# A change to a kernel

A Trainium2 kernel in raw Bass. Each change is traced through the code before it is run; then its result is given, and at the end why.

## The inputs

The reference program's inputs, by name, type and shape:

~~~text
x: float32 [4, 1024, 256]
ctx_768: float32 [4, 77, 192]
mask_BxS2_bf1: bool [4, 77]
L0_xattn_Wq: float32 [256, 256]
L0_xattn_bq: float32 [256]
L0_xattn_Wk: float32 [192, 256]
L0_xattn_bk: float32 [256]
L0_xattn_Wv: float32 [192, 256]
L0_xattn_bv: float32 [256]
L0_xattn_Wo: float32 [256, 256]
L0_xattn_bo: float32 [256]
L0_ffn_w_gate: float32 [768, 256]
L0_ffn_w_up: float32 [768, 256]
L0_ffn_w_down: float32 [256, 768]
L1_xattn_g_norm: float32 [256]
L1_xattn_null_kv: float32 [2, 64]
L1_xattn_Wq: float32 [256, 1024]
L1_xattn_Wkv: float32 [192, 2048]
L1_xattn_Wout: float32 [1024, 256]
L1_xattn_g_out: float32 [256]
L1_ffn_W: float32 [8, 256, 256]
L1_ffn_b: float32 [8, 256]
L1_ffn_Wg: float32 [8, 256]
L1_ffn_bg: float32 [8]
~~~

## The kernel

This version passes the check below. Parts that the changes do not touch are left out, as marked.

~~~python
from contextlib import ExitStack
import concourse.bass as bass
from concourse import mybir
from concourse.alu_op_type import AluOpType as ALU
F32 = mybir.dt.float32
F32R = mybir.dt.float32r
I16 = mybir.dt.int16
U16 = mybir.dt.uint16
U8 = mybir.dt.uint8
ACT = mybir.ActivationFunctionType
AX = mybir.AxisListType
RMAX = bass.bass_isa.ReduceOp.max
P = 128
B, SEQ, D = 4, 1024, 256
NKEY, CD = 77, 192
H = 16
NT = B * SEQ // P
TPB = SEQ // P
KT = D // P
CK = CD // 96
CP = CD // CK
KP = 80
QW = 4 * KP
SW = H * KP
# ... lines 25 to 31 left out
NE = 8
# ... lines 33 to 38 left out
class At:
    def __init__(self, t0, i=None):
        self.t0, self.i = t0, i
# ... lines 42 to 66 left out
class Slots:
    def __init__(self, order, place):
        self.banks, self.last, held = {}, {}, {}
        for n, x in enumerate(order):
            b = place(n, x[0], x[2])
            self.banks[x], self.last[x] = b, held.get(b)
            held[b] = x
    def bank(self, kind, t, k=0):
        return self.banks[kind, t.t0, k]
    def before(self, kind, t, k=0):
        last = self.last[kind, t.t0, k]
        return last and (last[0], t + (last[1] - t.t0), last[2])
def program(nc, x, ctx_kv, mask, w, out):
    stack = ExitStack()
    with stack:
        _program(nc, stack, x, ctx_kv, mask, w, out)
class Sems:
    def __init__(self, nc):
        self.nc, self.stack, self.nums = nc, ExitStack(), []
    def __call__(self, name):
        handle = self.stack.enter_context(self.nc.semaphore(name))
# ... lines 88 to 97 left out
def _program(nc, stack, x, ctx_kv, mask, w, out):
    sem = Sems(nc)
    def sbuf(st, name, shape, dt=F32):
        return st.enter_context(nc.sbuf_tensor(name, shape, dt))
    xs = sbuf(stack, "xs", [P, NT * D])
    ident = sbuf(stack, "ident", [P, P])
    mhalf = sbuf(stack, "mhalf", [P, 1])
# ... lines 105 to 107 left out
    cscr = nc.dram_tensor("context_scratch", (CP, CK * B * KP), F32, kind="Internal").ap()
    def xt(t):
        return xs[:, bass.ds(t.n * D, D)] if t.i is not None else xs[:, t.t0 * D:(t.t0 + 1) * D]
    def col(a, t, n=1):
        return a[:, bass.ds(t.n * n, n)] if t.i is not None else a[:, t.t0 * n:t.t0 * n + n]
    s_early, s_vw = stack.enter_context(nc.semaphore("early")), stack.enter_context(nc.semaphore("vw"))
    vscr = nc.dram_tensor("vw_scratch", (H, KP, B * D), F32, kind="Internal").ap()
    early = Early(nc, nc.sbuf_base, s_early, w, cscr)
    prep, until_ffn = ExitStack(), ExitStack()
    s_id = sem("s_id")
    ffnw = FfnWeights(nc, until_ffn, prep, sem, sbuf, ident)
# ... lines 119 to 126 left out
    s_x = [sem(f"s_x{b}") for b in range(B)]
    s_small = sem("s_small")
    s_ctx = sem("s_ctx")
    s_tbl = sem("s_tbl")
    s_cT = sem("s_cT")
    s_cTe = sem("s_cTe")
    s_k0 = sem("s_k0")
    s_k0e = sem("s_k0e")
    s_v0 = sem("s_v0")
    s_v0e = sem("s_v0e")
    with prep as st:
# ... lines 138 to 151 left out
        with nc.Block() as block:
            @block.sync
            def _(sp):
# ... lines 155 to 158 left out
                sp.dma_start(bv0[:], w["bv"].partition_broadcast(P)).then_inc(s_ctx, 16)
# ... lines 160 to 167 left out
            def _(act):
# ... lines 169 to 171 left out
                act.dma_start(bo0[:], w["bo"].partition_broadcast(P)).then_inc(s_small, 16)
# ... lines 173 to 177 left out
            def _(pool):
                pool.memset(ident[:], 0.0).then_inc(s_id, 1)
                pool.memset(mhalf[:], -0.5).then_inc(s_id, 1)
# ... lines 181 to 273 left out
    attention0(nc, sem, sbuf, xt, col, dict(
        s_x=s_x, ident=ident, mhalf=mhalf, wq=wq0, bq=bq0, wo=wo0, bo=bo0, keys=keys0, vals=vals0,
        hmean=hmean, hrstd=hrstd, hamax=hamax))
    att0.close()
    old, sem = sem, Sems(nc)
    ffn(nc, sem, old, sbuf, xs, dict(fw, ident=ident, hmean=hmean, hrstd=hrstd, hamax=hamax, early=early))
    until_ffn.close()
# ... lines 281 to 288 stand in the diff
        self.base = -(-base // 32) * 32 + self.keys
        self.s, self.w, self.cscr, self.end = s_early, w, cscr, self.base
        self.wkv = self.place(nc, "wkv", [CP, CK, 2 * H * D1])
        self.wq = self.place(nc, "wq1", [P, KT, H * D1])
        self.wo = self.place(nc, "wo1", [P, H * D1 // P, D])
        self.ctxT = self.place(nc, "ctxTb", [CP, CK, B, KP])
        self.gsc = self.place(nc, "gsc", [P, KT])
# ... lines 296 to 301 stand in the diff
    def place(self, nc, name, shape, dt=F32):
        t = nc.alloc_sbuf_tensor_at(name, shape, dt, offset=self.end)
        size = 1 if dt == U8 else 4
        for n in shape[1:]:
            size *= n
        self.end += -(-size // 32) * 32
        return t
    def load(self, sp):
        w = self.w
        sp.dma_start(self.wq[:], w["L1_xattn_Wq"].rearrange("(k p) n -> p k n", p=P)).then_inc(self.s, 16)
        sp.dma_start(self.ctxT[:].rearrange("p c b k -> p (c b k)"), self.cscr).then_inc(self.s, 16)
        sp.dma_start(self.wkv[:], w["L1_xattn_Wkv"].rearrange("(k p) n -> p k n", p=CP)).then_inc(self.s, 16)
        sp.dma_start(self.m8[:], w["mask_BxS2_bf1"].rearrange("b k -> (b k)").partition_broadcast(P)
                     .rearrange("p (b k) -> p b k", b=B)).then_inc(self.s, 16)
        for half in (slice(0, D1), slice(D1, P)):
            sp.dma_start(self.nk[half, :], w["L1_xattn_null_kv"][0].rearrange("(d a) -> d a", a=1)).then_inc(self.s, 16)
            sp.dma_start(self.nv[half, :], w["L1_xattn_null_kv"][1].rearrange("(d a) -> d a", a=1)).then_inc(self.s, 16)
        sp.dma_start(self.gsc[:], w["L1_xattn_g_norm"].rearrange("(k p) -> p k", p=P),
                     allow_slow_non_contiguous=True).then_inc(self.s, 16)
        sp.dma_start(self.wo[:], w["L1_xattn_Wout"].rearrange("(k p) n -> p k n", p=P)).then_inc(self.s, 16)
        sp.dma_start(self.gout[:], w["L1_xattn_g_out"].partition_broadcast(P)).then_inc(self.s, 16)
def prepare1(nc, st, sem, retired, sbuf, c):
    OD = H * D1
    NM = OD // P
    def s(name):
        return sem("p1_" + name)
# ... lines 328 to 334 stand in the diff
    nneg = sbuf(st, "nneg", [P, B])
    early = c["early"]
    assert nc.sbuf_base <= early.base
    sbuf(st, "early_fence", [P, (early.end - nc.sbuf_base + 31) // 4])
    wkv, wq, wo, ctxT, gsc = early.wkv, early.wq, early.wo, early.ctxT, early.gsc
    nk, nv, m8, gout = early.nk, early.nv, early.m8, early.gout
    with ExitStack() as tp:
# ... lines 342 to 349 left out
        KB, VB, AB, WB = pb[0], pb[1], pb[2:6], pb[6:8]
# ... lines 351 to 357 left out
        with nc.Block() as block:
            @block.sync
            def _(sp):
                retired.clear(sp)
                for m in range(NM):
                    sp.wait_ge(s_We, 4 * m + 4)
                    sp.dma_start(c["vscr"][2 * m:2 * m + 2].rearrange("h k n -> k h n"),
# ... lines 365 to 375 stand in the diff
                pool.memset(nve[:], 0.0).then_inc(s_const, 1)
                pool.wait_ge(s_const, 2)
                pool.memset(nve[:, :, NKEY:NKEY + 1], 1.0).then_inc(s_const, 1)
# ... lines 379 to 384 left out
            def _(pe):
                pe.wait_ge(early.s, early.count)
                for m in range(NM // 2):
                    if m >= 2:
                        pe.wait_ge(s_wTe, m - 1)
                    for n in range(2):
                        for k in range(KT):
                            last = pe.transpose(WB[m % 2][:, (2 * n + k) * P:(2 * n + k + 1) * P],
                                                wq[:, k, (2 * m + n) * P:(2 * m + n + 1) * P], c["ident"][:])
                    last.then_inc(s_wT, 1)
                for kind, n in order:
                    if kind in "kv":
                        bank, first, s_full, s_free = (KB, 0, s_k, s_km) if kind == "k" else (VB, OD, s_v, s_vm)
                        if n >= 1:
                            pe.wait_ge(s_free, n)
                        for k in range(CK):
                            last = pe.matmul(bank[:, 0:B * KP], wkv[:, k, first + n * P:first + (n + 1) * P],
# ... lines 402 to 427 left out
            def _(act):
                act.wait_ge(early.s, early.count)
                act.mul(gsc[:], gsc[:], D1 ** -0.5).then_inc(s_Ah, 1)
                for m in range(NM // 2):
                    act.wait_ge(s_wT, m + 1)
                    act.copy(wqT[:, 2 * m:2 * m + 2, :].rearrange("p m n -> p (m n)"), WB[m % 2][:]).then_inc(s_wTe, 1)
                for kind, n in order:
                    if kind == "a":
# ... lines 436 to 439 left out
                        act.activation(keysh[:, :, k, h * KP:(h + 1) * KP],
                                       AB[n % 4][:, 0:B * KP].rearrange("p (b k) -> p b k", b=B), ACT.Copy,
                                       scale=gsc[:, k:k + 1]).then_inc(s_Ah, 1)
                    elif kind == "w":
# ... lines 444 to 447 left out
                        for hh in range(2):
                            act.copy(stage[:, m % 2, hh, half * 2 * D:(half + 1) * 2 * D], WB[hh][0:KP, :]).then_inc(s_We, 1)
            @block.vector
            def _(dve):
                dve.wait_ge(early.s, early.count)
# ... lines 453 to 456 left out
                dve.tensor_reduce(nneg[:], mb[:, :, 0:NKEY], AX.X, ALU.add).then_inc(s_nv, 1)
# ... lines 458 to 461 left out
                dve.tensor_scalar(nneg[:], nneg[:], float(-NKEY), None, ALU.add).then_inc(s_nv, 1)
                dve.wait_ge(s_nv, 6)
                for kind, n in order:
# ... lines 465 to 479 left out
                    elif kind == "a":
# ... lines 481 to 483 left out
                        hi = keysh[:, :, k, h * KP:(h + 1) * KP]
                        dve.scalar_tensor_tensor(keysl[:, :, k, h * KP:(h + 1) * KP],
                                                 AB[n % 4][:, 0:B * KP].rearrange("p (b k) -> p b k", b=B),
# ... lines 487 to 493 stand in the diff
    E0 = D0 + 1
    def s(name):
        return sem("a0_" + name)
    s_stat, s_aggr, s_veps, s_rstd, s_xn = s("stat"), s("aggr"), s("veps"), s("rstd"), s("xn")
    s_xT, s_xTe, s_q, s_qe, s_S = s("xT"), s("xTe"), s("q"), s("qe"), s("S")
    s_mx, s_clip, s_sh, s_P = s("mx"), s("clip"), s("sh"), s("P")
    s_PT, s_PTe, s_PV, s_rec, s_O = s("PT"), s("PTe"), s("PV"), s("rec"), s("O")
    s_oT, s_oTe, s_y, s_xb, s_x1 = s("oT"), s("oTe"), s("y"), s("xb"), s("x1")
    s_st2, s_ag2, s_ve2, s_rs2, s_h, s_am = s("st2"), s("ag2"), s("ve2"), s("rs2"), s("h"), s("am")
    LO, HI, FIRST, LAST = 3, 26, -5, NT + 1
    with ExitStack() as st:
        ps = [st.enter_context(nc.psum_tensor(f"a0_ps{i}", [P, 512], F32)) for i in range(8)]
        S, R, X, PV, M = ps[0:2], ps[2:5], ps[5], ps[6], ps[7]
# ... lines 507 to 514 left out
        U = [sbuf(st, f"a0_U{i}", [P, SW]) for i in range(2)]
# ... lines 516 to 525 left out
        with nc.Block() as block:
            @block.tensor
            def _(pe):
                def scores(a, g):
                    if a.t0 >= 1 or g >= 2:
                        pe.wait_ge(s_clip, a.of(lambda n: 4 * n + g - 1))
                    pe.matmul(S[sb[g]][:, 0:QW], qT[a.p][:, g // 2, :],
                              c["keys"][:].rearrange("p b m h k -> p (b m h k)")[
                                  :, bass.ds(a.batch * (KT * 8 * KP) + g * QW, QW)],
                              start=True, stop=True).then_inc(s_S, 1)
                def probs_T(t, k):
# ... lines 537 to 540 left out
                    for n, j in enumerate(PTS[k]):
                        last = pe.transpose(R[k][:, n * P:(n + 1) * P], U[t.p][:, j * P:(j + 1) * P], c["ident"][:])
                    last.then_inc(s_PT, 1)
                def body(t):
# ... lines 545 to 553 left out
                    if new.ok():
# ... lines 555 to 559 left out
                        for k in range(KT):
                            last = pe.transpose(X[:, k * P:(k + 1) * P], xn[new.p][:, k * P:(k + 1) * P],
                                                c["ident"][:])
# ... lines 563 to 589 left out
                    if old.ok():
# ... lines 591 to 598 left out
                        last.then_inc(s_y, 1)
# ... lines 600 to 615 left out
            def _(act):
                def body(t):
# ... lines 618 to 625 left out
                    if new.ok():
# ... lines 627 to 629 left out
                        act.copy(xnT[new.p][:].rearrange("p k n -> p (k n)"), X[:, 0:D]).then_inc(s_xTe, 1)
                    if old.ok():
                        if old.t0 >= 2:
                            act.wait_ge(s_y, old.of(lambda n: n - 1))
                        act.wait_ge(s_oT, old.of(lambda n: n + 1))
                        act.copy(oT[old.p][:].rearrange("p k n -> p (k n)"), X[:, 0:D]).then_inc(s_oTe, 1)
# ... lines 636 to 653 left out
            def _(pool):
                def rsqrt(t, ve, rs, s_ve, s_rs):
                    pool.wait_ge(s_ve, t.of(lambda n: n + 1))
                    pool.tensor_tensor(rs[:, t.p:t.p + 1], ve[:, t.p:t.p + 1], c["mhalf"][:],
                                       ALU.pow).then_inc(s_rs, 1)
                def body(t):
# ... lines 660 to 669 left out
                    if t.ok():
                        pool.wait_ge(s_xn, t.of(lambda n: n + 1))
                        pool.tensor_tensor(xt(t), xt(t), c["bo"][:], ALU.add).then_inc(s_xb, 1)
# ... lines 673 to 677 left out
            def _(dve):
                def body(t):
# ... lines 680 to 701 left out
                    if old.ok():
                        dve.wait_ge(s_y, old.of(lambda n: n + 1))
                        dve.wait_ge(s_xb, old.of(lambda n: n + 1))
                        dve.tensor_tensor(xt(old), M[:, 0:D], xt(old), ALU.add).then_inc(s_x1, 1)
                    if b.ok():
# ... lines 707 to 711 left out
                        dve.tensor_scalar(xn[b.p][:], xt(b), xag[:, b.p, 0:1], xrs[:, b.p:b.p + 1],
                                          ALU.subtract, ALU.mult).then_inc(s_xn, 1)
                    if old.ok():
                        if not b.ok():
                            dve.wait_ge(s_x1, old.of(lambda n: n + 1))
                        dve.bn_stats(st2[:, old.p, :], xt(old)).then_inc(s_st2, 1)
                    if new.ok():
                        dve.bn_stats(stats[:, new.p, :], xt(new)).then_inc(s_stat, 1)
                    if done.ok():
                        dve.wait_ge(s_am, done.of(lambda n: n + 1))
                        dve.wait_ge(s_rs2, done.of(lambda n: n + 1))
                        dve.tensor_scalar(col(c["hamax"], done), amx[:, done.p:done.p + 1], yrs[:, done.p:done.p + 1],
                                          None, ALU.mult)
                        dve.tensor_copy(col(c["hrstd"], done), yrs[:, done.p:done.p + 1])
# ... lines 726 to 747 left out
                    if old.ok():
# ... lines 749 to 751 left out
                        dve.tensor_scalar(hb[:, old.p, :], xt(old), yag[:, old.p, 0:1], None,
                                          ALU.subtract).then_inc(s_h, 1)
                        dve.tensor_copy(col(c["hmean"], old), yag[:, old.p, 0:1])
                        dve.wait_ge(s_h, old.of(lambda n: n + 1))
# ... lines 756 to 764 left out
def attention1(nc, sem, sbuf, xt, c):
    PTS = [range(0, 4), range(4, 8), range(8, 10)]
    sb = [0, 1, 2, 0]
    def s(name):
        return sem("a1_" + name)
    s_stat, s_aggr, s_veps, s_rstd, s_xn = s("stat"), s("aggr"), s("veps"), s("rstd"), s("xn")
    s_xT, s_xTe, s_xl, s_S, s_mx, s_U, s_P = s("xT"), s("xTe"), s("xl"), s("S"), s("mx"), s("U"), s("P")
# ... lines 772 to 778 stand in the diff
        S, R, X, Y = ps[0:3], ps[3:6], ps[6], ps[7]
        stats = sbuf(st, "a1_stats", [P, 2, 6])
        xag = sbuf(st, "a1_xag", [P, 2, 2])
# ... lines 782 to 787 left out
        U = [sbuf(st, f"a1_U{i}", [P, SW]) for i in range(2)]
# ... lines 789 to 791 left out
        rc = [sbuf(st, f"a1_rc{i}", [P, H]) for i in range(2)]
        st2 = sbuf(st, "a1_st2", [P, 2, 6])
        yag = sbuf(st, "a1_yag", [P, 2, 2])
# ... lines 795 to 810 stand in the diff
                    if g == 3:
                        pe.wait_ge(s_U, a.of(lambda n: 4 * n + 1))
                    elif a.t0 >= 1:
                        pe.wait_ge(s_U, a.of(lambda n: 4 * n - 4 + (4 if g == 0 else g + 1)))
                    n = 0
                    for x_, k_ in ((xnT, "keysh"), (xnl, "keysh"), (xnT, "keysl")):
                        for k in range(KT):
                            last = pe.matmul(
                                S[sb[g]][:, 0:QW], x_[a.p][:, k, :],
                                c[k_][:].rearrange("p b m n -> p (b m n)")[
                                    :, bass.ds(a.batch * (KT * SW) + k * SW + g * QW, QW)],
# ... lines 822 to 824 left out
                def probs_T(t, k):
# ... lines 826 to 829 left out
                    for n, j in enumerate(PTS[k]):
                        last = pe.transpose(R[k][:, n * P:(n + 1) * P], U[t.p][:, j * P:(j + 1) * P], c["ident"][:])
                    last.then_inc(s_PT, 1)
                def body(t):
# ... lines 834 to 843 left out
                    if new.ok():
# ... lines 845 to 847 left out
                        for k in range(KT):
                            last = pe.transpose(X[:, k * P:(k + 1) * P], xn[new.p][:, k * P:(k + 1) * P],
                                                c["ident"][:])
                        last.then_inc(s_xT, 1)
                    if nxt.ok():
# ... lines 853 to 858 stand in the diff
                            pe.wait_ge(s_y2, t.of(lambda n: n))
                        for k, js in enumerate(PTS):
                            pe.wait_ge(s_PTe, t.of(lambda n: 3 * n + k + 1))
                            for j in js:
                                last = pe.matmul(
                                    Y[:, 0:D], PTs[t.p][:, j, :],
                                    c["VW"][:].rearrange("p b j d -> p (b j d)")[
                                        :, bass.ds(t.batch % 2 * (NJ * D) + j * D, D)],
                                    start=(j == 0), stop=(j == NJ - 1))
                        last.then_inc(s_y, 1)
                pipeline(pe, body, FIRST, LAST, LO, HI)
            @block.scalar
            def _(act):
                def body(t):
                    if t.ok():
                        if t.t0 >= 2:
                            act.wait_ge(s_y, t.of(lambda n: n - 1))
                        for k, js in enumerate(PTS):
                            act.wait_ge(s_PT, t.of(lambda n: 3 * n + k + 1))
                            act.copy(PTs[t.p][:, js[0]:js[-1] + 1, :].rearrange("p j n -> p (j n)"),
                                     R[k][:, 0:len(js) * P]).then_inc(s_PTe, 1)
                    a = t + 3
                    if a.ok():
# ... lines 882 to 884 left out
                        act.copy(xnT[a.p][:].rearrange("p k n -> p (k n)"), X[:, 0:D]).then_inc(s_xTe, 1)
                    a = t + -1
                    if a.ok():
                        act.wait_ge(s_y, a.of(lambda n: n + 1))
# ... lines 889 to 894 stand in the diff
                        act.activation(U[a.p][:], U[a.p][:], ACT.Exp).then_inc(s_P, 1)
                pipeline(act, body, FIRST, LAST, LO, HI)
            @block.gpsimd
            def _(pool):
                def rsqrt(t, ve, rs, s_ve, s_rs):
                    pool.wait_ge(s_ve, t.of(lambda n: n + 1))
                    pool.tensor_tensor(rs[:, t.p:t.p + 1], ve[:, t.p:t.p + 1], c["mhalf"][:],
                                       ALU.pow).then_inc(s_rs, 1)
                def body(t):
# ... lines 904 to 915 left out
                    if a.ok():
                        pool.wait_ge(s_h, a.of(lambda n: n + 1))
                        pool.tensor_tensor(yb[a.p][:], yb[a.p][:], c["gout"][:], ALU.mult).then_inc(s_yg, 1)
                        pool.wait_ge(s_yg, a.of(lambda n: n + 1))
                        pool.tensor_tensor(xt(a), xt(a), yb[a.p][:], ALU.add).then_inc(s_x1, 1)
                pipeline(pool, body, FIRST, LAST, LO, HI)
            @block.vector
            def _(dve):
                def remainder(a):
# ... lines 925 to 927 left out
                    dve.tensor_tensor(xnl[a.p][:].rearrange("p k n -> p (k n)"), X[:, 0:D],
                                      xnT[a.p][:].rearrange("p k n -> p (k n)").bitcast(F32),
                                      ALU.subtract).then_inc(s_xl, 1)
                def sums(a):
# ... lines 932 to 934 left out
                    dve.scalar_tensor_tensor(den[a.p][:], heads(U[a.p])[:, :, NKEY],
                                             c["nneg"][:, bass.ds(a.batch, 1)], sm[a.p][:],
# ... lines 937 to 939 left out
                def body(t):
# ... lines 941 to 943 left out
                    def quad(g):
                        return S[sb[g]][:, 0:QW].rearrange("p (h k) -> p h k", k=KP)
# ... lines 946 to 949 left out
                    def shift(g):
# ... lines 951 to 955 left out
                        dve.tensor_tensor(U[a.p][:, g * QW:(g + 1) * QW].rearrange("p (h k) -> p h k", k=KP),
                                          quad(g), mx[a.p][:, 4 * g:4 * g + 4].unsqueeze(2).broadcast_to([P, 4, KP]),
                                          ALU.subtract).then_inc(s_U, 1)
# ... lines 959 to 969 left out
                    if b.ok():
                        dve.wait_ge(s_rstd, b.of(lambda n: n + 1))
                        if b.t0 >= 2:
# ... lines 973 to 978 stand in the diff
                        dve.bn_stats(st2[:, old.p, :], yb[old.p][:]).then_inc(s_st2, 1)
                    if new.ok():
                        dve.bn_stats(stats[:, new.p, :], xt(new)).then_inc(s_stat, 1)
# ... lines 982 to 985 left out
                    if done.ok():
                        dve.wait_ge(s_rs2, done.of(lambda n: n + 1))
                        dve.tensor_scalar(yb[done.p][:], yb[done.p][:], yag[:, done.p, 0:1], yrs[:, done.p:done.p + 1],
                                          ALU.subtract, ALU.mult).then_inc(s_h, 1)
# ... lines 990 to 997 left out
                    if new.ok():
                        dve.wait_ge(s_aggr, new.of(lambda n: n + 1))
# ... lines 1000 to 1005 stand in the diff
        self.wTl = sbuf(keep, "wTl", [P, 2, KT, FI], F32R)
        self.dTh = sbuf(keep, "dTh", [P, FI // P, D], F32R)
        self.dTl = sbuf(keep, "dTl", [P, FI // P, D], F32R)
        self.ident, self.temp, self.nc, self.sbuf = ident, temp, nc, sbuf
        self.s_w = [sem(f"fw_in{i}") for i in range(3)]
        self.s_wb, self.s_q, self.s_f, self.s_wd = sem("fw_b"), sem("fw_q"), sem("fw_f"), sem("fw_d")
        self.s_wT, self.s_wh, self.s_wl = sem("fw_T"), sem("fw_h"), sem("fw_l")
    def scratch(self):
        nc, temp, sbuf = self.nc, self.temp, self.sbuf
        self.raw = [sbuf(temp, f"f_raw{i}", [P, 2 * FI]) for i in range(3)]
# ... lines 1016 to 1019 left out
        self.R = [temp.enter_context(nc.psum_tensor(f"fw_ps{i}", [P, 512], F32)) for i in range(4)]
    def blocks(self, n):
        i, m = n // 3, 2 * (n % 3)
        if i < 2:
            return [self.raw[i][:, (m + a) * D + k * P:(m + a) * D + (k + 1) * P]
                    for k in range(KT) for a in range(2)]
        return [self.raw[2][:, o * FI + (m + a) * P:o * FI + (m + a + 1) * P] for a in range(2) for o in range(2)]
    def part(self, n, high):
        i, m = n // 3, 2 * (n % 3)
        if i < 2:
            return (self.wTh if high else self.wTl)[:, i, :, m * P:(m + 2) * P]
        return (self.dTh if high else self.dTl)[:, m:m + 2, :]
    def bank(self, n):
        return self.R[n % 4][:].rearrange("p (k n) -> p k n", k=2)
    def load(self, sp, w):
        for i, n in enumerate(("L0_ffn_w_up", "L0_ffn_w_gate", "L0_ffn_w_down")):
            sp.dma_start(self.raw[i][:].rearrange("p (m n) -> p m n", n=w[n].shape[1]),
                         w[n].rearrange("(m p) n -> p m n", p=P)).then_inc(self.s_w[i], 16)
    def quantise(self, dve):
        for i in range(3):
            wa, wr = self.wa[:, i, :], self.wr[:, i, :]
            dve.wait_ge(self.s_w[i], 16)
            blk = self.raw[i][:].rearrange("p (b k) -> p b k", k=32)
# ... lines 1043 to 1050 left out
    def to_float(self, act):
        for i in range(3):
            act.wait_ge(self.s_q, i + 1)
            act.copy(self.raw[i][:], self.wq[:, i, :]).then_inc(self.s_f, 1)
    def dequantise(self, pool):
        for i in range(3):
            pool.wait_ge(self.s_f, i + 1)
            blk = self.raw[i][:].rearrange("p (b k) -> p b k", k=32)
            pool.tensor_tensor(blk, blk, self.wa[:, i, :].unsqueeze(2).broadcast_to([P, self.NB, 32]),
                               ALU.mult).then_inc(self.s_wd, 1)
    def transpose(self, pe):
        for n in range(9):
            pe.wait_ge(self.s_wd, n // 3 + 1)
            if n >= 4:
                pe.wait_ge(self.s_wl, n - 3)
            for j, src in enumerate(self.blocks(n)):
                last = pe.transpose(self.R[n % 4][:, j * P:(j + 1) * P], src, self.ident[:])
            last.then_inc(self.s_wT, 1)
    def high(self, act):
        for n in range(9):
            act.wait_ge(self.s_wT, n + 1)
            act.copy(self.part(n, True), self.bank(n)).then_inc(self.s_wh, 1)
    def remainder(self, dve):
        for n in range(9):
            dve.wait_ge(self.s_wh, n + 1)
            dve.tensor_tensor(self.part(n, False), self.bank(n), self.part(n, True).bitcast(F32),
                              ALU.subtract).then_inc(self.s_wl, 1)
def ffn(nc, sem, retired, sbuf, xs, c):
# ... lines 1079 to 1085 left out
    def s(n):
        return sem("f_" + n)
# ... lines 1088 to 1095 left out
    with ExitStack() as st:
# ... lines 1097 to 1104 left out
        ps = [st.enter_context(nc.psum_tensor(f"f_ps{i}", [P, 512], F32)) for i in range(8)]
        T, R, Y = ps[0:2], ps[2:6], ps[4:8]
# ... lines 1107 to 1112 left out
        class Region:
            def __init__(self, at):
                self.at = at
# ... lines 1116 to 1170 left out
        with nc.Block() as block:
# ... lines 1172 to 1175 left out
            def _(dve):
# ... lines 1177 to 1183 left out
                def body(t):
                    a = t + 1
                    if 0 <= a.t0 < NCH:
                        if a.t0 >= 2:
                            dve.wait_ge(s_mm, a.of(lambda n: MF * (n - 1)))
                        for k in range(KT):
                            dve.wait_ge(s_hi, a.of(lambda n: 2 * n + k + 1))
                            dve.tensor_tensor(hl[a.p][:, k, :], T[k][:], hh[a.p][:, k, :].bitcast(F32),
                                              ALU.subtract).then_inc(s_hl, 1)
# ... lines 1193 to 1238 left out
            def _(act):
                def gate_out(t, ms):
                    for m in ms if 0 <= t.t0 < NCH else ():
                        act.wait_ge(s_mm, t.of(lambda n: MF * n + m + 1))
                        act.copy(gate_tile(t, m), R[(m + 2 * t.t0) % 4][:]).then_inc(s_ev, 1)
                def body(t):
                    a = t + 1
                    if 0 <= a.t0 < NCH:
# ... lines 1247 to 1249 left out
                        for k in range(KT):
                            act.copy(hh[a.p][:, k, :], T[k][:]).then_inc(s_hh, 1)
                            act.copy(hiT[:, k, bass.ds(a.n * CW, CW)], T[k][:]).then_inc(s_hi, 1)
                    gate_out(t, range(0, 4))
                    a = t + 2
                    if 0 <= a.t0 < NCH:
                        act.wait_ge(s_hq, a.of(lambda n: n + 1))
                        act.copy(hb[:], hq[:]).then_inc(s_hf, 1)
# ... lines 1258 to 1260 left out
        with nc.Block() as block:
# ... lines 1262 to 1273 left out
            def _(act):
                def high(t):
                    if t.t0 >= 1:
                        act.wait_ge(s_um, t.of(lambda n: MF * n))
                    act.copy(bh[:], hiT[:, :, bass.ds(t.n * CW, CW)]).then_inc(s_bh, 1)
# ... lines 1279 to 1314 left out
            def _(dve):
# ... lines 1316 to 1319 left out
                def remainder(t):
# ... lines 1321 to 1323 left out
                    dve.tensor_tensor(bl[:], hiT[:, :, bass.ds(t.n * CW, CW)], bh[:].bitcast(F32),
                                      ALU.subtract).then_inc(s_bl, 1)
# ... lines 1326 to 1352 left out
        with nc.Block() as block:
# ... lines 1354 to 1363 left out
            def _(sp):
                def load(t):
                    if t.t0 >= 2:
                        sp.wait_ge(s_uq, t.of(lambda n: n - 1))
                    sp.dma_start(ul[t.p][:], uscr[bass.ds(t.n, 1)].rearrange("u p n -> p (u n)")
                                 ).then_inc(s_ul[t.p], 16)
# ... lines 1370 to 1390 left out
        with nc.Block() as block:
            @block.sync
            def _(sp):
                sp.wait_ge(s_oq, last_early)
                c["early"].load(sp)
            @block.vector
            def _(dve):
                def body(t):
                    a = t + 1
                    for k in range(TC):
                        if k < UC and 0 <= a.t0 < NCH:
# ... lines 1402 to 1405 left out
                            dve.tensor_tensor(ol[a.p][:, k, :], oq[(k + a.t0) % 2][:], oh[a.p][:, k, :].bitcast(F32),
                                              ALU.subtract).then_inc(s_ol, 1)
                        if 0 <= t.t0 < NCH:
                            dve.wait_ge(s_dn, t.of(lambda n: TC * n + k + 1))
                            xv = xs[:, bass.ds((t.n * TC + k) * D, D)]
# ... lines 1411 to 1414 left out
            def _(act):
                def body(t):
                    for k in range(UC):
# ... lines 1418 to 1424 left out
                        act.copy(oh[t.p][:, k, :], q[:]).then_inc(s_oh, 1)
                pipeline(act, body, 0, NCH - 1, 2, 5)
            @block.tensor
            def _(pe):
                def body(t):
                    for j in range(TC):
# ... lines 1431 to 1436 left out
                        for o_, w_ in ((oh, dTh), (ol, dTh), (oh, dTl)):
                            for k in range(MF):
                                lhs = o_[t.p][:, k // 2, (k % 2) * CW + j * P:(k % 2) * CW + (j + 1) * P]
                                last = pe.matmul(Y[j][:, 0:D], lhs, w_[:, k, :], start=(n == 0),
# ... lines 1441 to 1444 left out
def moe(nc, stack, sem, sbuf, xs, xt, col, c, out):
    def s(name):
        return sem("m_" + name)
# ... lines 1448 to 1469 stand in the diff
        rstd = sbuf(st, "m_rstd", [P, 2])
        xn = [sbuf(st, f"m_xn{i}", [P, D]) for i in range(2)]
        xh = [sbuf(st, f"m_xh{i}", [P, KT, P], F32R) for i in range(2)]
        xl = [sbuf(st, f"m_xl{i}", [P, KT, P], F32R) for i in range(2)]
        lg = [sbuf(st, f"m_lg{i}", [P, NE]) for i in range(2)]
        ls = [sbuf(st, f"m_ls{i}", [P, NE]) for i in range(2)]
        ex = [sbuf(st, f"m_ex{i}", [P, NE]) for i in range(2)]
        m1 = [sbuf(st, f"m_max{i}", [P, 1]) for i in range(2)]
        top = [sbuf(st, f"m_top{i}", [P, NE]) for i in range(2)]
        idx = [sbuf(st, f"m_idx{i}", [P, NE], U16) for i in range(2)]
        fi = [sbuf(st, f"m_fi{i}", [P, 2]) for i in range(2)]
        sel = [sbuf(st, f"m_sel{i}", [P, 2, NE]) for i in range(2)]
        es = [sbuf(st, f"m_es{i}", [P, 1]) for i in range(2)]
        rs = [sbuf(st, f"m_rs{i}", [P, 1]) for i in range(2)]
        g = [sbuf(st, f"m_g{i}", [P, NE]) for i in range(2)]
# ... lines 1485 to 1494 stand in the diff
                for k in range(KT):
                    last = pe.matmul(o_, x_[a.p][:, k, :], w_[:, k, cols], start=(n == 0), stop=(n == 3 * KT - 1))
                    n += 1
            return last
# ... lines 1499 to 1518 stand in the diff
                    elif t.t0 >= 1:
                        pe.wait_ge(s_sc, t.of(lambda n: 4 * (n - 1) + 2 * q - 2))
# ... lines 1521 to 1533 stand in the diff
                        product(pe, a, GL[:, 0:NE], slice(EW, EW + NE)).then_inc(s_lg, 1)
                    if t.ok():
# ... lines 1536 to 1539 left out
                        pe.transpose(GT[0:NE, 0:P], g[t.p][:], c["ident"][:]).then_inc(s_gT, 1)
                    a = t + 2
                    if a.ok():
# ... lines 1543 to 1545 left out
                        for k in range(KT):
                            last = pe.transpose(T[:, k * P:(k + 1) * P], xn[a.p][:, k * P:(k + 1) * P], c["ident"][:])
                        last.then_inc(s_xT, 1)
                    if t.ok():
# ... lines 1550 to 1552 left out
                        if t.t0 >= 1:
                            pe.wait_ge(s_acc, t.of(lambda n: NA * n))
                        pe.matmul(BO[:, 0:D], gT[t.p][:], be[:], start=True, stop=True).then_inc(s_bias, 1)
# ... lines 1556 to 1564 stand in the diff
                                   scale=g[t.p][:, 4 + e:5 + e]).then_inc(s_sc, 1)
                def body(t):
                    a = t + 1
# ... lines 1568 to 1570 left out
                    if t.ok():
# ... lines 1572 to 1574 left out
                        act.copy(gT[t.p][:], GT[0:NE, 0:P]).then_inc(s_gTe, 1)
# ... lines 1576 to 1580 left out
                    if a.ok():
# ... lines 1582 to 1584 left out
                        act.copy(xh[a.p][:].rearrange("p k n -> p (k n)"), T[:, 0:D]).then_inc(s_xh, 1)
# ... lines 1586 to 1590 left out
            def _(pool):
                for e in range(NE):
                    pool.memset(iota[:, e:e + 1], float(e)).then_inc(s_c, 1)
                def body(t):
# ... lines 1595 to 1602 left out
                    if a.ok():
                        pool.wait_ge(s_veps, a.of(lambda n: n + 1))
                        pool.tensor_tensor(rstd[:, a.p:a.p + 1], ve[:, a.p:a.p + 1], c["mhalf"][:],
                                           ALU.pow).then_inc(s_rstd, 1)
# ... lines 1607 to 1619 stand in the diff
                    sp.dma_start(out.rearrange("b (h t p) d -> (b h) p t d", p=P, t=TO)[bass.ds(b, 1)]
                                 .rearrange("b p t d -> p (b t) d"),
                                 xs[:, bass.ds(b * (TO * D), TO * D)].rearrange("p (t d) -> p t d", d=D)
                                 ).then_inc(s_out, 16)
# ... lines 1624 to 1633 stand in the diff
                            return
                        dve.wait_ge(s_E, t.of(lambda n: NB * n + e // 2 + 1))
                        dve.wait_ge(s_acc, t.of(lambda n: NA * n + e))
                        dve.scalar_tensor_tensor(xt(t), X[e // 2][:, (e % 2) * D:(e % 2 + 1) * D],
                                                 g[t.p][:, e:e + 1], xt(t), ALU.mult, ALU.add).then_inc(s_acc, 1)
# ... lines 1639 to 1641 left out
                    if a.ok():
                        one = a.of(lambda n: n + 1)
                        dve.wait_ge(s_lg, one)
                        dve.tensor_tensor(lg[p][:], GL[:, 0:NE], bg[:], ALU.add).then_inc(s_l, 1)
                    add(1)
                    if a.ok():
                        dve.wait_ge(s_l, one)
# ... lines 1649 to 1651 left out
                    if a.ok():
                        dve.wait_ge(s_m1, one)
                        dve.wait_ge(s_top, one)
                        dve.tensor_scalar(ls[p][:], lg[p][:], m1[p][:, 0:1], None, ALU.subtract).then_inc(s_sh, 1)
# ... lines 1656 to 1661 left out
                    if b.ok():
                        dve.wait_ge(s_acc, b.of(lambda n: NA * (n + 1)))
                        dve.wait_ge(s_half, b.of(lambda n: n + 1))
                        dve.tensor_tensor(xt(b), half[b.p][:, 0, :], xt(b), ALU.add).then_inc(s_done, 1)
# ... lines 1666 to 1681 left out
                    if b.ok():
# ... lines 1683 to 1685 left out
                        dve.tensor_tensor(xl[b.p][:].rearrange("p k n -> p (k n)"), T[:, 0:D],
                                          xh[b.p][:].rearrange("p k n -> p (k n)").bitcast(F32),
                                          ALU.subtract).then_inc(s_xl, 1)
                    if t.ok():
                        dve.wait_ge(s_bias, t.of(lambda n: n + 1))
                        dve.wait_ge(s_acc, t.of(lambda n: NA * n + 4))
                        dve.tensor_tensor(xt(t), BO[:, 0:D], xt(t), ALU.add).then_inc(s_acc, 1)
                    a, b = t + 4, t + 3
                    if a.ok():
                        dve.bn_stats(stats[:, a.p, :], xt(a)).then_inc(s_stat, 1)
                        dve.wait_ge(s_stat, a.of(lambda n: n + 1))
                    if b.ok():
# ... lines 1698 to 1700 left out
                        dve.tensor_scalar(xn[b.p][:], xt(b), ag[:, b.p, 0:1], rstd[:, b.p:b.p + 1],
                                          ALU.subtract, ALU.mult).then_inc(s_xn, 1)
# ... lines 1703 to 1729 left out
~~~

## The check

Each version is built for the chip and then run in the instruction-level simulator with its race detector on. The run must end, and the outputs must be finite and agree with the reference within bounds. A version can fail by a data race, a semaphore race, a deadlock, NaN or inf, wrong values, a read of memory that it has not written, or a refusal by the build. The simulator fills memory that was never written with NaN and refuses most reads of bytes that still belong to an earlier tile.

## Change 1, to the kernel above

~~~diff
--- before.py
+++ after.py
@@ -281,8 +281,9 @@
     old, sem = sem, Sems(nc)
     with ExitStack() as att1:
         p1 = prepare1(nc, att1, sem, old, sbuf, dict(ident=ident, early=early, s_vw=s_vw, vscr=vscr))
-        attention1(nc, sem, sbuf, xt, dict(p1, ident=ident, mhalf=mhalf, s_vw=s_vw, vscr=vscr))
-    moe(nc, stack, sem, sbuf, xs, xt, col, dict(w, ident=ident, mhalf=mhalf), out)
+        mw = MoeWeights(nc, sem, p1["base"], early, w, ident)
+        attention1(nc, sem, sbuf, xt, dict(p1, ident=ident, mhalf=mhalf, s_vw=s_vw, vscr=vscr, mw=mw))
+    moe(nc, stack, sem, sbuf, xs, xt, col, dict(w, ident=ident, mhalf=mhalf, mw=mw), out)
 class Early:
     def __init__(self, nc, base, s_early, w, cscr):
         self.keys = 2 * B * KT * SW * 4 + 2 * NJ * D * 4 + 32
@@ -296,6 +297,7 @@
         self.nk = self.place(nc, "nk", [P, 1])
         self.nv = self.place(nc, "nv", [P, 1])
         self.m8 = self.place(nc, "m8", [P, B, NKEY], U8)
+        self.gout_at = self.end
         self.gout = self.place(nc, "gout", [P, D])
         self.bytes = self.end - self.base
         self.count = 11 * 16
@@ -328,7 +330,7 @@
     s_const, s_nv, s_wT, s_wTe = s("const"), s("nv"), s("wT"), s("wTe")
     s_k, s_km, s_ke, s_A, s_Ah, s_Al = s("k"), s("km"), s("ke"), s("A"), s("Ah"), s("Al")
     s_v, s_vm, s_ve, s_W, s_We, s_st = s("v"), s("vm"), s("ve"), s("W"), s("We"), [s("st0"), s("st1")]
-    s_vw = c["s_vw"]
+    base = nc.sbuf_base
     keysh = sbuf(st, "keysh", [P, B, KT, SW], F32R)
     keysl = sbuf(st, "keysl", [P, B, KT, SW], F32R)
     VW = sbuf(st, "VW1", [P, 2, NJ, D])
@@ -365,11 +367,6 @@
                                  stage[:, m % 2]).then_inc(s_st[m % 2], 16)
                 for i in range(2):
                     sp.wait_ge(s_st[i], 16 * NM // 2)
-                for b in range(2):
-                    if b >= 1:
-                        sp.wait_ge(s_vw, 16 * b)
-                    sp.dma_start(VW[:, b], c["vscr"][:, :, b * D:(b + 1) * D].rearrange("h k d -> (h k) d")
-                                 .rearrange("(j p) d -> p j d", p=P)).then_inc(s_vw, 16)
             @block.gpsimd
             def _(pool):
                 pool.memset(mb[:], 0.0).then_inc(s_const, 1)
@@ -487,7 +484,7 @@
                                                  gsc[:, k:k + 1], hi.bitcast(F32), ALU.mult,
                                                  ALU.subtract).then_inc(s_Al, 1)
     retired.stack.close()
-    return dict(keysh=keysh, keysl=keysl, VW=VW, nneg=nneg, gout=gout)
+    return dict(base=base, keysh=keysh, keysl=keysl, VW=VW, nneg=nneg, gout=gout)
 def attention0(nc, sem, sbuf, xt, col, c):
     PTS = [range(0, 4), range(4, 8), range(8, 10)]
     sb = [0, 1, 0, 1]
@@ -772,7 +769,8 @@
     s_sm, s_den, s_rec, s_N, s_PT, s_PTe = s("sm"), s("den"), s("rec"), s("N"), s("PT"), s("PTe")
     s_y, s_y2, s_st2, s_ag2, s_ve2, s_rs2 = s("y"), s("y2"), s("st2"), s("ag2"), s("ve2"), s("rs2")
     s_h, s_yg, s_x1 = s("h"), s("yg"), s("x1")
-    s_vw = c["s_vw"]
+    s_vw, mw = c["s_vw"], c["mw"]
+    W_AT = {NT - 2: range(0, 3), NT - 1: range(3, 6), NT: range(6, 9)}
     LO, HI, FIRST, LAST = 3, 26, -5, NT + 1
     with ExitStack() as st:
         ps = [st.enter_context(nc.psum_tensor(f"a1_ps{i}", [P, 512], F32)) for i in range(8)]
@@ -795,16 +793,22 @@
         yve = sbuf(st, "a1_yve", [P, 2])
         yrs = sbuf(st, "a1_yrs", [P, 2])
         yb = [sbuf(st, f"a1_yb{i}", [P, D]) for i in range(2)]
+        def weights_at(t):
+            return W_AT.get(t.t0, ()) if t.i is None else ()
         def heads(u):
             return u[:].rearrange("p (h k) -> p h k", k=KP)
         with nc.Block() as block:
             @block.sync
             def _(sp):
-                for b in range(2, B):
-                    sp.wait_ge(s_y, TPB * (b - 1))
-                    sp.wait_ge(s_vw, 16 * b)
+                for b in range(B):
+                    if b >= 1:
+                        sp.wait_ge(s_vw, 16 * b)
+                    if b >= 2:
+                        sp.wait_ge(s_y, TPB * (b - 1))
                     sp.dma_start(c["VW"][:, b % 2], c["vscr"][:, :, b * D:(b + 1) * D].rearrange("h k d -> (h k) d")
                                  .rearrange("(j p) d -> p j d", p=P)).then_inc(s_vw, 16)
+                    if b == 1:
+                        mw.load(sp)
             @block.tensor
             def _(pe):
                 def scores(a, g):
@@ -853,6 +857,8 @@
                         scores(nxt, 1)
                         scores(nxt, 2)
                         scores(nxt, 3)
+                    for n in weights_at(t):
+                        mw.transpose(pe, S, n)
                     if t.ok():
                         pe.wait_ge(s_vw, t.batch * 16 + 16)
                         if t.t0 >= 1:
@@ -889,6 +895,8 @@
                         if a.t0 >= 2:
                             act.wait_ge(s_x1, a.of(lambda n: n - 1))
                         act.copy(yb[a.p][:], Y[:, 0:D]).then_inc(s_y2, 1)
+                    for n in weights_at(t):
+                        mw.high(act, S, n)
                     a = t + 2
                     if a.ok():
                         act.wait_ge(s_U, a.of(lambda n: 4 * n + 4))
@@ -973,6 +981,8 @@
                             dve.wait_ge(s_xT, b.of(lambda n: n - 1))
                         dve.tensor_scalar(xn[b.p][:], xt(b), xag[:, b.p, 0:1], xrs[:, b.p:b.p + 1],
                                           ALU.subtract, ALU.mult).then_inc(s_xn, 1)
+                    for n in weights_at(t):
+                        mw.low(dve, S, n)
                     old, new, done = t + -1, t + 5, t + -2
                     if old.ok():
                         dve.wait_ge(s_y2, old.of(lambda n: n + 1))
@@ -1000,6 +1010,56 @@
                         dve.tensor_scalar(xve[:, new.p:new.p + 1], xag[:, new.p, 1:2], 1.0 + EPS, EPS * EPS,
                                           ALU.mult, ALU.add).then_inc(s_veps, 1)
                 pipeline(dve, body, FIRST, LAST, LO, HI)
+class MoeWeights:
+    def __init__(self, nc, sem, base, early, w, ident):
+        EW = NE * D
+        keys = B * KT * SW * 4
+        at = -(-base // 32) * 32
+        self.wh = nc.alloc_sbuf_tensor_at("m_wh", [P, KT, EW + NE], F32R, offset=at)
+        self.wl = nc.alloc_sbuf_tensor_at("m_wl", [P, KT, EW + NE], F32R, offset=at + keys)
+        assert KT * (EW + NE) * 4 <= 2 * KT * SW * 4
+        self.raw = nc.alloc_sbuf_tensor_at("m_raw", [P, NE, 2, D], F32, offset=early.base)
+        at = early.base + NE * 2 * D * 4
+        self.rg = nc.alloc_sbuf_tensor_at("m_rg", [NE, D], F32, offset=at)
+        self.be = nc.alloc_sbuf_tensor_at("m_be", [NE, D], F32, offset=at + D * 4)
+        self.bg = nc.alloc_sbuf_tensor_at("m_bg", [P, NE], F32, offset=at + 2 * D * 4)
+        assert at + 2 * D * 4 + NE * 4 <= early.gout_at
+        self.end, self.EW, self.w, self.ident = early.end, EW, w, ident
+        self.s_in = [sem(f"mw_in{i}") for i in range(3)]
+        self.s_c, self.s_T, self.s_h, self.s_l = sem("mw_c"), sem("mw_T"), sem("mw_h"), sem("mw_l")
+    def load(self, sp):
+        w = self.w
+        for h in range(2):
+            sp.dma_start(self.raw[:, 4 * h:4 * h + 4].rearrange("p e m d -> p (e m) d"),
+                         w["L1_ffn_W"][4 * h:4 * h + 4].rearrange("e (m p) d -> p (e m) d", p=P)
+                         ).then_inc(self.s_in[h], 16)
+        sp.dma_start(self.rg[:], w["L1_ffn_Wg"]).then_inc(self.s_in[2], 16)
+        sp.dma_start(self.be[:], w["L1_ffn_b"]).then_inc(self.s_c, 16)
+        sp.dma_start(self.bg[:], w["L1_ffn_bg"].partition_broadcast(P)).then_inc(self.s_c, 16)
+    def bank(self, banks, n):
+        return banks[n % 3][:].rearrange("p (k o) -> p k o", k=KT)[:, :, 0:D if n < NE else NE]
+    def part(self, w_, n):
+        return w_[:, :, n * D:(n + 1) * D] if n < NE else w_[:, :, self.EW:self.EW + NE]
+    def transpose(self, pe, banks, n):
+        pe.wait_ge(self.s_in[n // 4], 16)
+        if n >= 3:
+            pe.wait_ge(self.s_l, n - 2)
+        for k in range(KT):
+            if n < NE:
+                for m in range(2):
+                    last = pe.transpose(banks[n % 3][:, k * D + m * P:k * D + (m + 1) * P],
+                                        self.raw[:, n, m, k * P:(k + 1) * P], self.ident[:])
+            else:
+                last = pe.transpose(banks[n % 3][:, k * D:k * D + NE], self.rg[:, k * P:(k + 1) * P],
+                                    self.ident[0:NE, 0:NE])
+        last.then_inc(self.s_T, 1)
+    def high(self, act, banks, n):
+        act.wait_ge(self.s_T, n + 1)
+        act.copy(self.part(self.wh, n), self.bank(banks, n)).then_inc(self.s_h, 1)
+    def low(self, dve, banks, n):
+        dve.wait_ge(self.s_h, n + 1)
+        dve.tensor_tensor(self.part(self.wl, n), self.bank(banks, n), self.part(self.wh, n).bitcast(F32),
+                          ALU.subtract).then_inc(self.s_l, 1)
 class FfnWeights:
     def __init__(self, nc, keep, temp, sem, sbuf, ident):
         self.wTh = sbuf(keep, "wTh", [P, 2, KT, FI], F32R)
@@ -1448,22 +1508,19 @@
     NB = NE // 2
     EW = NE * D
     NA = 5
-    s_w, s_wT, s_wh, s_wl, s_c = [s(f"w{i}") for i in range(3)], s("wT"), s("wh"), s("wl"), s("c")
+    s_c = s("c")
     s_stat, s_aggr, s_veps, s_rstd, s_xn = s("stat"), s("aggr"), s("veps"), s("rstd"), s("xn")
     s_xT, s_xh, s_xl, s_lg, s_E = s("xT"), s("xh"), s("xl"), s("lg"), s("E")
     s_l, s_top, s_idx, s_fi, s_sel, s_sh, s_ex = s("l"), s("top"), s("idx"), s("fi"), s("sel"), s("sh"), s("ex")
     s_r, s_g, s_gT, s_gTe, s_bias, s_acc = s("r"), s("g"), s("gT"), s("gTe"), s("bias"), s("acc")
     s_out, s_m1, s_sc, s_h1, s_half, s_done = s("out"), s("m1"), s("sc"), s("h1"), s("half"), s("done")
     with ExitStack() as st:
-        wh = sbuf(st, "m_wh", [P, KT, EW + NE], F32R)
-        wl = sbuf(st, "m_wl", [P, KT, EW + NE], F32R)
-        be = sbuf(st, "m_be", [NE, D])
-        bg = sbuf(st, "m_bg", [P, NE])
+        mw = c["mw"]
+        wh, wl, be, bg = mw.wh, mw.wl, mw.be, mw.bg
+        sbuf(st, "m_fence", [P, (mw.end - nc.sbuf_base + 31) // 4])
         iota = sbuf(st, "m_iota", [P, NE])
         ps = [st.enter_context(nc.psum_tensor(f"m_ps{i}", [P, 512], F32)) for i in range(8)]
         X, T, GL, GT, BO = ps[0:4], ps[4], ps[5], ps[6], ps[7]
-        raw = sbuf(st, "m_raw", [P, NE, 2, D])
-        rg = sbuf(st, "m_rg", [NE, D])
         stats = sbuf(st, "m_stats", [P, 2, 6])
         ag = sbuf(st, "m_ag", [P, 2, 2])
         ve = sbuf(st, "m_ve", [P, 2])
@@ -1485,10 +1542,6 @@
         gT = [sbuf(st, f"m_gT{i}", [NE, P]) for i in range(2)]
         half = [sbuf(st, f"m_half{i}", [P, 4, D]) for i in range(2)]
         FIRST, LAST, LO, HI = -4, NT, 4, 27
-        def bank(n):
-            return ps[n % 4][:].rearrange("p (k o) -> p k o", k=KT)[:, :, 0:D if n < NE else NE]
-        def part(w_, n):
-            return w_[:, :, n * D:(n + 1) * D] if n < NE else w_[:, :, EW:EW + NE]
         def product(pe, a, o_, cols):
             n = 0
             for x_, w_ in ((xh, wh), (xl, wh), (xh, wl)):
@@ -1499,20 +1552,6 @@
         with nc.Block() as block:
             @block.tensor
             def _(pe):
-                for n in range(NE + 1):
-                    if n % 4 == 0:
-                        pe.wait_ge(s_w[n // 4], 16)
-                    if n >= 4:
-                        pe.wait_ge(s_wl, n - 3)
-                    for k in range(KT):
-                        if n < NE:
-                            for m in range(2):
-                                last = pe.transpose(ps[n % 4][:, k * D + m * P:k * D + (m + 1) * P],
-                                                    raw[:, n, m, k * P:(k + 1) * P], c["ident"][:])
-                        else:
-                            last = pe.transpose(ps[n % 4][:, k * D:k * D + NE], rg[:, k * P:(k + 1) * P],
-                                                c["ident"][0:NE, 0:NE])
-                    last.then_inc(s_wT, 1)
                 def experts(t, q):
                     if t.t0 >= 1 and q < 2:
                         pe.wait_ge(s_acc, t.of(lambda n: NA * (n - 1) + 2 * q + 2))
@@ -1521,13 +1560,13 @@
                     product(pe, t, X[q][:], slice(q * 2 * D, (q + 1) * 2 * D)).then_inc(s_E, 1)
                 def body(t):
                     if t.t0 == 0:
-                        pe.wait_ge(s_c, 32 + NE)
+                        pe.wait_ge(mw.s_c, 32)
                     if t.ok():
                         experts(t, 0)
                     a = t + 1
                     if a.ok():
                         if a.t0 == 0:
-                            pe.wait_ge(s_wl, NE + 1)
+                            pe.wait_ge(mw.s_l, NE + 1)
                         pe.wait_ge(s_xl, a.of(lambda n: n + 1))
                         if a.t0 >= 1:
                             pe.wait_ge(s_l, a.of(lambda n: n))
@@ -1556,9 +1595,6 @@
                 pipeline(pe, body, FIRST, LAST, LO, HI)
             @block.scalar
             def _(act):
-                for n in range(NE + 1):
-                    act.wait_ge(s_wT, n + 1)
-                    act.copy(part(wh, n), bank(n)).then_inc(s_wh, 1)
                 def weigh(t, e):
                     act.wait_ge(s_E, t.of(lambda n: NB * n + 3 + e // 2))
                     act.activation(half[t.p][:, e, :], X[2 + e // 2][:, (e % 2) * D:(e % 2 + 1) * D], ACT.Copy,
@@ -1607,13 +1643,6 @@
                 pipeline(pool, body, FIRST, LAST, LO, HI)
             @block.sync
             def _(sp):
-                for h in range(2):
-                    sp.dma_start(raw[:, 4 * h:4 * h + 4].rearrange("p e m d -> p (e m) d"),
-                                 c["L1_ffn_W"][4 * h:4 * h + 4].rearrange("e (m p) d -> p (e m) d", p=P)
-                                 ).then_inc(s_w[h], 16)
-                sp.dma_start(rg[:], c["L1_ffn_Wg"]).then_inc(s_w[2], 16)
-                sp.dma_start(be[:], c["L1_ffn_b"]).then_inc(s_c, 16)
-                sp.dma_start(bg[:], c["L1_ffn_bg"].partition_broadcast(P)).then_inc(s_c, 16)
                 TO = TPB // 4
                 with sp.Fori(0, NT // TO) as b:
                     sp.wait_ge(s_done, b * TO + TO)
@@ -1624,10 +1653,8 @@
                 sp.wait_ge(s_out, 16 * (NT // TO))
             @block.vector
             def _(dve):
-                for n in range(NE + 1):
-                    dve.wait_ge(s_wh, n + 1)
-                    dve.tensor_tensor(part(wl, n), bank(n), part(wh, n).bitcast(F32), ALU.subtract).then_inc(s_wl, 1)
-                dve.wait_ge(s_c, 32 + NE)
+                dve.wait_ge(s_c, NE)
+                dve.wait_ge(mw.s_c, 32)
                 def body(t):
                     def add(e):
                         if not t.ok():
~~~

### Trace

1. The hunks in order.
 - Driver: `MoeWeights` is made after `prepare1` and passed on as `mw`.
 - `Early`: records `gout_at`.
 - `prepare1`: saves `base`; drops the VW loads and `s_vw`; returns `base`.
 - `attention1`: `W_AT` puts weights 0-2, 3-5, 6-8 at t0 = 30, 31, 32. SP loads all four VW batches and calls `mw.load` after batch 1. PE, ACT and DVE gain transpose, high and low on banks `S`.
 - `MoeWeights`: fixed-address wh, wl, raw, rg, be, bg, and seven semaphores.
 - `moe`: loses its prologue, loads and tensors; gains a fence; waits move to `mw.s_c` and `mw.s_l`, with `s_c` reduced to NE.

2. Addresses. keysh is 4·2·1280·4 = 40960 bytes, batch-major, 10240 per batch. wh is 2·2056·4 = 16448 bytes, so it lies within batches 0 and 1 (20480). wl starts 40960 later, in the same batches of keysl. raw is 8·2·256·4 = 16384 bytes at `early.base`, exactly the size of `wkv` (2·2048·4). rg, be and bg take 1024 + 1024 + 32 bytes inside the 8192 of `wq`. `gout`, needed to the end of attention1, is higher, and an assert guards it. `early.base` is past keysh, keysl, VW (20480) and the 32 bytes for `nneg`. No live buffer is covered.

3. Do the wh and wl writes race with key reads? The writes start at t0 = 30, with tiles 24-31 in batch 3. PE reads batches 0 and 1 in scores of tiles 0-15, long before transpose 0 on the same queue. The Trainium skill's TensorE page states that matmuls complete in program order, so `act.wait_ge(self.s_T, n + 1)` covers those reads for wh. DVE then waits on `s_h`, which follows. Closed.

4. Does the raw load overtake readers of `wkv` or `wq`? Those readers are PE instructions in the Block of `prepare1`; the transposes and key and value products there are awaited by ACT and DVE consumers. `mw.load` is in the next Block. The tables of `Early` are not otherwise used by attention1 except `gout`. Closed.

5. VW. SP first issues batch 0; at b = 1 it waits `s_vw` 16; at b = 2 it waits 32 and `s_y` 8; at b = 3, 48 and 16. PE waits `t.batch * 16 + 16`, that is 16, 32, 48, 64. Only one VW transfer is in flight, so no wait can be met by a mixture. Slot 0 is rewritten for batch 2 after eight completed Y products. `vscr` is complete through both `s_st` waits in `prepare1`. `s_vw` is from the outer stack and is no longer touched before. Closed.

6. Input semaphores. n = 0..3 waits `s_in[0]`, 4..7 `s_in[1]`, 8 `s_in[2]`; each receives one DMA of 16. `s_c` receives two, and both users wait for the full 32. raw is written for all partitions, eight experts and both m. The rg transposes read [8, 128] with an 8 by 8 identity and write [128, 8], which is what `bank` selects. An expert bank is 2·256 fp32 = 2 KiB, one bank. ACT and DVE each read one PSUM tensor. Operands legal.

7. Bank reuse. n = 3 waits `s_l` ≥ 1, so DVE has finished bank 0, and ACT finished before it through `s_h`. n = 8 waits 6, which covers n = 5 on bank 2. ACT's and DVE's reads of one bank are serial. Good among the weights themselves.

8. Does n = 0..2 overwrite `S` before the last scores are consumed? No `s_U` wait stands in `transpose`. ACT's Exp is on `t + 2`, so shifts presumably run for t + 2, and tile 31 is scored about t0 = 29. Scores(31, 3) go to S[0], (31, 1) to S[1], (31, 2) to S[2]. In body 30 PE passes lines 834 to 843, left out, before the weight transposes; ACT's body 30 needs `s_PT` of tile 30, so probabilities of tile 30 are transposed by then, maybe there. If their input semaphore is raised after DVE's shifts of tile 31, DVE's order closes the hazard; sums of tile 30 would come in DVE's body 29, where those shifts are, but lines 959 to 969, which place them, are left out. A PE wait for tile 31's own probabilities would close it too. If neither holds, PE writes a bank that DVE may still be reading, a `PSUM_COLLISION` by the Trainium skill's PSUM page. The printed lines do not settle this; it stays the main risk.

9. Deadlock. PE body 30: transposes 0-2, then Y(30), which needs `s_PTe` of 30. ACT body 30 makes those copies first, then copies Y(29), whose `s_y` came in PE body 29, then high 0-2. DVE low 0-2 follows, then `s_y2` of 29, already produced by ACT before high. PE body 31 waits `s_l` 1..3 from DVE body 30. Body 32 runs with `t.ok()` false; the weights stand outside that test, and LAST is 33. At HI = 26 the dynamic loop has ended, so `t.i is None` holds. All nine run once. No cycle.

10. `moe`. PE waits `mw.s_l` ≥ 9 at t = -1 before any product; wl's last write implies wh's last write through `s_h`. `be` is read after `mw.s_c` 32, `bg` by DVE after the same. Pool's iota raises `s_c` to 8, which DVE awaits. The fence reaches `early.end`, so xn, xh, half and the rest cannot land on wh, wl, be or bg. Local `s_l` and `mw.s_l` are different objects. The fence is about 139 KB, and the tensors above it about 16 KB, less than attention1 held above the same fence. Closed.

11. Semaphores: the new seven replace six of `moe`, and come from `sem` after `retired` was cleared and closed in `prepare1`. Nothing clears them during use.

12. Weighing. Address reuse, loads, counts and the moved waits hold. The riskiest new access is the first transposes into `S` at t0 = 30; the printed lines suggest an ordering through DVE's body 29 and the probabilities of tile 30, without proving it. A pass is the likelier forecast, with a PSUM race as the alternative.

Verdict before the run: it passes the check (chance of passing: 66 in 100).

### Result

The version failed with a data race.

~~~text
PsumBankConflict: PSUM bank conflict (core 0): PE WRITE(a1_ps0) and the earlier DVE READ(a1_ps0) both use PSUM bank 0, partitions 0-31, and nothing orders them: the earlier instruction is DVE instruction #1834 and engine PE is only synchronized with DVE instructions through #1829.
Prior Instruction I-7976 : DVE TensorTensor wait:S[a1_mx]>=128 out=[dt.float32@a1_U1_set+960:[[1280, 128], [1, 320]]] in=[dt.float32@a1_ps0_set:[[512, 128], [1, 320]], dt.float32@a1_mx1_set+12:[[16, 128], [1, 4], [0, 80]]] op=AluOpType.subtract  update:S[a1_U]++1
Current Instruction I-7080 :  PE Matmult wait:S[mw_in0]>=16 out=[dt.float32@a1_ps0_set:[[512, 128], [1, 128]]] in=[dt.float32@ident_set:[[128, 128], [1, 128]], dt.float32@m_raw_6151_set:[[4096, 128], [1, 128]]] start_tensor_calc=True stop_tensor_calc=True is_transpose=True tile_size=(128, 128) tile_position=(0, 0) 
~~~

## Trying a fix

Step 8 found this fault. The PE WRITE(a1_ps0) is transpose 0, waiting only for mw_in0 16; the DVE READ is shift(3) of tile 31, at U offset 960 = 3·320, after a1_mx 128. Its increment makes s_U 4·NT = 128, which covers S[1] and S[2] too.

~~~diff
--- before.py
+++ after.py
@@ -859,4 +859,6 @@
                         scores(nxt, 3)
                     for n in weights_at(t):
+                        if n == 0:
+                            pe.wait_ge(s_U, 4 * NT)
                         mw.transpose(pe, S, n)
                     if t.ok():
~~~

The wait puts every shift of tile 31 before transpose 0; later weights follow on PE's queue. A deadlock is unlikely: scores(31) precede the wait, and ACT's Exp of tile 31 already waits for s_U 128 before ACT body 30 supplies what Y(30) needs. The count 128 is the final one, so no increment follows. What remains is a second fault, in the reused addresses or in moe, that this stop hid. Chance of passing: 88 in 100.

The patched version passed the check.

The run confirms that the wait orders tile 31's shifts before transpose 0 and that no second fault or deadlock was hidden; the patched version was not run on a chip. It cures the fault and keeps the whole change. Bank 0 needs exactly 128; weights 1 and 2 would need only 126 and 127, but they follow weight 0 on the same queue, so in this order the wait holds them no longer than bank 0 needs.

## Why change 1 failed

The rule is on the Trainium skill's PSUM page: two engines on one bank and quadrant collide, mostly with wrong data for the reader, so on a chip DVE's read could return wrong scores when the two overlap (not run).

Before the change, the next tile's `scores` waited on `s_U` before reusing each bank. After tile 31 no scores followed and nothing else in attention1 wrote `S`, so no wait was needed there.

The trace in hindsight. Step 8 found the place: "No `s_U` wait stands in `transpose`". It then let two orderings that it had only supposed lower the risk: that tile 31's own probabilities or DVE's body 29 would close the hazard. The message shows that neither does: at transpose 0, PE is synchronized with DVE only through #1829, and shift(3) of tile 31 is #1834. Step 12 turned the two suppositions into a forecast of a pass.

Printed lines weighed against it. `pe.wait_ge(s_U, a.of(lambda n: 4 * n + 1))` gives 125 for tile 31, only the first of its four shifts. The waits that cover the other three stand in `elif a.t0 >= 1`, in the next tile's scores, and tile 31 has no next tile. ACT's copies out of `R` for tile 30 stand in body 30, and the printed PE wait for them is at Y(30), after the weights; a transpose of tile 31's probabilities into the same `R` banks before that point was therefore unlikely.

Step 7's "Good among the weights themselves" holds, but says nothing of the bank's previous user. Step 9's absence of a cycle fits the pass of the patched version.

To carry over. When new writes take over PSUM banks after a loop's last tile, check which wait frees each bank from its last reader: a protection that sits in the next tile's work is gone once no next tile follows.
